# Context-chunk loads moved from the sync queue to the scalar queue, with the scalar engine's early-phase order rearranged

A Trainium2 kernel in raw Bass, reviewed for correctness before it was run.

## The reference

~~~python
import numpy as np
import jax
import jax.numpy as jnp
def _softmax(x, axis=-1):
    return jax.nn.softmax(x, axis=axis)
def _gelu(x):
    return jax.nn.gelu(x, approximate=True)
def _silu(x):
    return jax.nn.silu(x)
def _sigmoid(x):
    return jax.nn.sigmoid(x)
def _layernorm(x, axis=-1, eps=1e-05):
    m = jnp.mean(x, axis=axis, keepdims=True)
    v = jnp.var(x, axis=axis, keepdims=True)
    return (x - m) / jnp.sqrt(v + eps)
def _scatter_add(tgt, idx, src, axis=0):
    return tgt.at[idx].add(src)
def _segment_sum(src, seg, n):
    return jax.ops.segment_sum(src, seg, n)
kernel_name = 'mk_xattn_seq_d1_seqx_r8_61e8bb'
def setup_inputs(seed: int=0):
    np.random.seed(seed)
    _w = jnp.asarray
    def _rec_inputs():
        import jax
        import jax.numpy as jnp
        _rk = jax.random.key(seed)
        x = 7.22e-05 + 1 * jax.random.normal(jax.random.fold_in(_rk, 1), (8, 256, 256), jnp.float32)
        _lenS = 256 - jax.random.randint(jax.random.fold_in(_rk, 7), (8,), 0, max(1, 256 // 4) + 1, jnp.int32)
        _lenS2 = 1601 - jax.random.randint(jax.random.fold_in(_rk, 8), (8,), 0, max(1, 1601 // 4) + 1, jnp.int32)
        _ctx_2048P = jax.random.normal(jax.random.fold_in(_rk, 11), (8, 16, 256), jnp.float32)
        _ctx_2048c = jax.random.dirichlet(jax.random.fold_in(_rk, 511), 0.3 * jnp.ones((16,), jnp.float32), (8, 1601))
        _ctx_2048t = jnp.einsum('bsk,bkd->bsd', _ctx_2048c, _ctx_2048P)
        _ctx_2048t = _ctx_2048t * jax.lax.rsqrt(jnp.mean(jnp.square(_ctx_2048t)) + 1e-12) * 0.953939
        ctx_2048 = 2.81802e-05 + 1.00001 * (_ctx_2048t + 0.3 * jax.random.normal(jax.random.fold_in(_rk, 611), (8, 1601, 256), jnp.float32))
        _validS = jnp.arange(256)[None, :] < _lenS[:, None]
        _validS2 = jnp.arange(1601)[None, :] < _lenS2[:, None]
        _causal = jnp.tril(jnp.ones((256, 256), dtype=bool))
        mask_BxS2_bf1 = jnp.ones((8, 1601), dtype=bool)
        return (x, ctx_2048, mask_BxS2_bf1)
    x, ctx_2048, mask_BxS2_bf1 = _rec_inputs()
    def _L0_xattn_setup():
        import jax, jax.numpy as jnp
        import numpy as np
        D = 256
        H = 16
        HD = D // H
        INNER = 4 * D
        EPS = 1e-05
        def layer_norm(x, w, b):
            mu = jnp.mean(x, axis=-1, keepdims=True)
            var = jnp.mean(jnp.square(x - mu), axis=-1, keepdims=True)
            return (x - mu) * jax.lax.rsqrt(var + EPS) * w + b
        key = jax.random.key(seed)
        ks = jax.random.split(key, 12)
        B, LQ, LK = (4, 128, 256)
        std = 0.02
        inp = {'hidden_states': jax.random.normal(ks[0], (B, LQ, D), jnp.float32), 'encoder_hidden_states': jax.random.normal(ks[1], (B, LK, D), jnp.float32), 'encoder_attention_mask': jnp.ones((B, LK), dtype=bool), 'ln1_w': jnp.ones((D,), jnp.float32), 'ln1_b': jnp.zeros((D,), jnp.float32), 'q_w': jax.random.normal(ks[2], (D, D), jnp.float32) * std, 'q_b': jnp.zeros((D,), jnp.float32), 'k_w': jax.random.normal(ks[3], (D, D), jnp.float32) * std, 'k_b': jnp.zeros((D,), jnp.float32), 'v_w': jax.random.normal(ks[4], (D, D), jnp.float32) * std, 'v_b': jnp.zeros((D,), jnp.float32), 'cproj_w': jax.random.normal(ks[5], (D, D), jnp.float32) * std, 'cproj_b': jnp.zeros((D,), jnp.float32), 'ln2_w': jnp.ones((D,), jnp.float32), 'ln2_b': jnp.zeros((D,), jnp.float32), 'fc_w': jax.random.normal(ks[6], (D, INNER), jnp.float32) * std, 'fc_b': jnp.zeros((INNER,), jnp.float32), 'proj_w': jax.random.normal(ks[7], (INNER, D), jnp.float32) * std, 'proj_b': jnp.zeros((D,), jnp.float32)}
        return inp
    _L0_xattn_all = _L0_xattn_setup()
    _L0_xattn_in = {k: v for k, v in _L0_xattn_all.items() if k in ('ln1_w', 'ln1_b', 'q_w', 'q_b', 'k_w', 'k_b', 'v_w', 'v_b', 'cproj_w', 'cproj_b', 'ln2_w', 'ln2_b', 'fc_w', 'fc_b', 'proj_w', 'proj_b')}
    del _L0_xattn_all
    return {'x': x, 'ctx_2048': ctx_2048, 'mask_BxS2_bf1': mask_BxS2_bf1, 'L0_xattn_ln1_w': _L0_xattn_in['ln1_w'], 'L0_xattn_ln1_b': _L0_xattn_in['ln1_b'], 'L0_xattn_q_w': _L0_xattn_in['q_w'], 'L0_xattn_q_b': _L0_xattn_in['q_b'], 'L0_xattn_k_w': _L0_xattn_in['k_w'], 'L0_xattn_k_b': _L0_xattn_in['k_b'], 'L0_xattn_v_w': _L0_xattn_in['v_w'], 'L0_xattn_v_b': _L0_xattn_in['v_b'], 'L0_xattn_cproj_w': _L0_xattn_in['cproj_w'], 'L0_xattn_cproj_b': _L0_xattn_in['cproj_b'], 'L0_xattn_ln2_w': _L0_xattn_in['ln2_w'], 'L0_xattn_ln2_b': _L0_xattn_in['ln2_b'], 'L0_xattn_fc_w': _L0_xattn_in['fc_w'], 'L0_xattn_fc_b': _L0_xattn_in['fc_b'], 'L0_xattn_proj_w': _L0_xattn_in['proj_w'], 'L0_xattn_proj_b': _L0_xattn_in['proj_b']}
def reference(x, ctx_2048, mask_BxS2_bf1, L0_xattn_ln1_w, L0_xattn_ln1_b, L0_xattn_q_w, L0_xattn_q_b, L0_xattn_k_w, L0_xattn_k_b, L0_xattn_v_w, L0_xattn_v_b, L0_xattn_cproj_w, L0_xattn_cproj_b, L0_xattn_ln2_w, L0_xattn_ln2_b, L0_xattn_fc_w, L0_xattn_fc_b, L0_xattn_proj_w, L0_xattn_proj_b):
    import jax
    import jax.numpy as jnp
    def _L0_xattn_ref(hidden_states, encoder_hidden_states, encoder_attention_mask, ln1_w, ln1_b, q_w, q_b, k_w, k_b, v_w, v_b, cproj_w, cproj_b, ln2_w, ln2_b, fc_w, fc_b, proj_w, proj_b):
        import jax, jax.numpy as jnp
        import numpy as np
        D = 256
        H = 16
        HD = D // H
        INNER = 4 * D
        EPS = 1e-05
        def layer_norm(x, w, b):
            mu = jnp.mean(x, axis=-1, keepdims=True)
            var = jnp.mean(jnp.square(x - mu), axis=-1, keepdims=True)
            return (x - mu) * jax.lax.rsqrt(var + EPS) * w + b
        B, LQ, _ = hidden_states.shape
        LK = encoder_hidden_states.shape[1]
        residual = hidden_states
        x = layer_norm(hidden_states, ln1_w, ln1_b)
        q = (x @ q_w + q_b).reshape(B, LQ, H, HD).transpose(0, 2, 1, 3)
        k = (encoder_hidden_states @ k_w + k_b).reshape(B, LK, H, HD).transpose(0, 2, 1, 3)
        v = (encoder_hidden_states @ v_w + v_b).reshape(B, LK, H, HD).transpose(0, 2, 1, 3)
        scale = 1.0 / np.sqrt(HD).astype(np.float32)
        scores = jnp.einsum('bhqd,bhkd->bhqk', q, k) * scale
        mask = encoder_attention_mask[:, None, None, :]
        mask_value = jnp.finfo(scores.dtype).min
        scores = jnp.where(mask, scores, mask_value)
        attn = jax.nn.softmax(scores, axis=-1)
        out = jnp.einsum('bhqk,bhkd->bhqd', attn, v)
        out = out.transpose(0, 2, 1, 3).reshape(B, LQ, D)
        out = out @ cproj_w + cproj_b
        hidden = out + residual
        residual = hidden
        y = layer_norm(hidden, ln2_w, ln2_b)
        y = jax.nn.gelu(y @ fc_w + fc_b, approximate=True)
        y = y @ proj_w + proj_b
        return residual + y
    x = _L0_xattn_ref(x, ctx_2048, mask_BxS2_bf1, L0_xattn_ln1_w, L0_xattn_ln1_b, L0_xattn_q_w, L0_xattn_q_b, L0_xattn_k_w, L0_xattn_k_b, L0_xattn_v_w, L0_xattn_v_b, L0_xattn_cproj_w, L0_xattn_cproj_b, L0_xattn_ln2_w, L0_xattn_ln2_b, L0_xattn_fc_w, L0_xattn_fc_b, L0_xattn_proj_w, L0_xattn_proj_b)
    return x
_drawn_inputs = setup_inputs
def setup_inputs(seed=0):
    import zlib
    import numpy as np
    out = dict(_drawn_inputs(seed))
    spreads = {'L0_xattn_ln1_w': (1.0, 0.6),
     'L0_xattn_ln1_b': (0.0, 0.8),
     'L0_xattn_q_b': (0.0, 0.8),
     'L0_xattn_k_b': (0.0, 0.8),
     'L0_xattn_v_b': (0.0, 0.1),
     'L0_xattn_cproj_b': (0.0, 0.1),
     'L0_xattn_ln2_w': (1.0, 0.6),
     'L0_xattn_ln2_b': (0.0, 0.735),
     'L0_xattn_fc_b': (0.0, 0.1),
     'L0_xattn_proj_b': (0.0, 0.1)}
    factors = {'L0_xattn_q_w': 8.0, 'L0_xattn_k_w': 8.0}
    for name, (base, spread) in spreads.items():
        noise = np.random.default_rng([zlib.crc32(name.encode()), seed]).standard_normal(out[name].shape)
        drawn = base * np.exp(spread * noise) if base else spread * noise
        out[name] = jnp.asarray(drawn.astype(out[name].dtype))
    for name, factor in factors.items():
        out[name] = (out[name] * factor).astype(out[name].dtype)
    return out
~~~

## The kernel before

This version passed the check below.

Parts that the change does not touch are left out, as marked.

~~~python
from contextlib import ExitStack
import numpy as np
import concourse.bass as bass
from concourse import mybir
F32 = mybir.dt.float32
F32R = mybir.dt.float32r
BF16 = mybir.dt.bfloat16
U8 = mybir.dt.uint8
I32 = mybir.dt.int32
ALU = mybir.AluOpType
ACT = mybir.ActivationFunctionType
AX = mybir.AxisListType
P = 128
B, LQ, LK, D = 8, 256, 1601, 256
H, HD = 16, 16
INNER = 4 * D
KC = D // P
TOK = B * LQ // P
QT = LQ // P
KT = -(-LK // P)
KP = KT * P
TAIL = LK - (KT - 1) * P
HG = 4
SLOTS = H // HG
HM = P // HD
VW = HD + 1
NT = [3, 3, 3, 4]
CH = len(NT)
T0 = [sum(NT[:c]) for c in range(CH)]
NK = [min(LK, (T0[c] + NT[c]) * P) - T0[c] * P for c in range(CH)]
NKE = [n + n % 2 for n in NK]
NKM = max(NKE)
QSTACK = ((0, 3), (3, 2), (5, 1))
ROWS = 6 * HD
MASKROW, MAXROW = ROWS, ROWS + 1
KROWS = ROWS + 4
SCALE = 1.0 / float(np.sqrt(HD))
EPS = 1e-5
MASKED = 1e30
LARGE = 1e30
TG = 512
NTG = B * LQ // TG
TT = TG // P
NI = INNER // P
QG = HG * LQ
PBUF = 4
LAG = 2
MAXSTEPS = [1, 3, 5, 7]
OPENSTEPS = [5, 6, 7, 9]
class Section:
    pass
BLOCKKEYS = [[(q * 256, q, 0, 256) for q in range(QT)]]
ALLKEYS = [[(0, q, k, min(401, LK - k))] for q in range(QT) for k in range(0, LK, 401)]
def build(nc, x, ctx_t, mask, w_kv, w_qc, fc, pj, cols, rows, ident, out):
    stack = ExitStack()
    with stack:
        def sb(name, shape, dt, where=stack):
            return where.enter_context(nc.sbuf_tensor(name, shape, dt))
        def sem(name):
            return stack.enter_context(nc.semaphore(name))
        k_scr = nc.dram_tensor("k_scr", [B, 2, 3, P, KP], BF16).ap()
        v_scr = nc.dram_tensor("v_scr", [B, SLOTS, P, KT * HG * VW], F32).ap()
        q_scr = nc.dram_tensor("q_scr", [B, 2, 3, P, LQ], BF16).ap()
        mask_scr = nc.dram_tensor("mask_scr", [B, LK], BF16).ap()
        some_scr = nc.dram_tensor("some_scr", [1, B], F32).ap()
        S = stack.enter_context(nc.psum_tensor("S", [P, 4, 512], F32))
        O = stack.enter_context(nc.psum_tensor("O", [P, 2, 512], F32))
        MB = stack.enter_context(nc.psum_tensor("MB", [P, 512], F32))
        XB = stack.enter_context(nc.psum_tensor("XB", [P, 512], F32))
# ... lines 70 to 96 left out
        w_lo = sb("w_lo", [P, 2, KC, D], F32R, early)
        cT = sb("cT", [P, 2, KC, NKM], F32, early)
        c_hi = sb("c_hi", [P, CH, KC, NKM], F32R, early)
        c_lo = sb("c_lo", [P, CH, KC, NKM], F32R, early)
# ... lines 101 to 142 left out
        cols_in, rows_in, wkv_in, wqc_in, idn_in, x_in, xrest_in, mask_in = map(
            sem, ("cols_in", "rows_in", "wkv_in", "wqc_in", "idn_in", "x_in", "xrest_in", "mask_in"))
        ctx_in = [sem(f"ctx_in{c}") for c in range(CH)]
        k_out = [sem(f"k_out{i}") for i in range(2)]
        v_out = [sem(f"v_out{i}") for i in range(2)]
# ... lines 148 to 151 left out
        pads_set, w_split, mask_steps = map(sem, ("pads_set", "w_split", "mask_steps"))
        hi_done, lo_done = sem("hi_done"), sem("lo_done")
        k_ready, kh_done, kres_done, km_done, kl_done = map(
            sem, ("k_ready", "kh_done", "kres_done", "km_done", "kl_done"))
# ... lines 156 to 167 left out
        KRES0 = 4
        V0 = 4
        KL0 = OUT0 = 1
        QF0 = 1
        EXP0 = 2
        O0 = 2
        ONE = 1
        def section(name, maxima):
            s = Section()
            s.maxima = maxima
            s.uses = HG * len(maxima) + 1
            s.slot_in = [sem(f"{name}_slot_in{i}") for i in range(SLOTS)]
            s.mrow_in = [sem(f"{name}_mrow_in{i}") for i in range(SLOTS)]
            s.scores_done = sem(f"{name}_scores_done")
            s.exp_done = sem(f"{name}_exp_done")
            s.o_ready = sem(f"{name}_o_ready")
            s.o_taken = sem(f"{name}_o_taken")
            s.max_ready = sem(f"{name}_max_ready")
            s.max_taken = sem(f"{name}_max_taken")
            s.mx_done = sem(f"{name}_mx_done")
            s.m_steps = sem(f"{name}_m_steps")
            s.mrow_done = sem(f"{name}_mrow_done")
            s.x_ready = sem(f"{name}_x_ready")
            s.x_taken = sem(f"{name}_x_taken")
            s.rec_done = sem(f"{name}_rec_done")
            s.h_steps = sem(f"{name}_h_steps")
            s.var_done = sem(f"{name}_var_done")
            s.root_done = sem(f"{name}_root_done")
            s.rstd_steps = sem(f"{name}_rstd_steps")
            s.yn0_done = sem(f"{name}_yn0_done")
            return s
        XU = SLOTS + 2
        LNVAR = 2 * QT + 1
        LNSTEPS = LNVAR + 5
        HEAD = TOK - QT
        first = section("first", BLOCKKEYS)
        whole = section("whole", ALLKEYS)
        def failed(eng):
            eng.wait_ge(flag_done, 1)
            return eng.If(eng.value_load(flag[0:1, 0:1], min_val=0, max_val=1) < 1)
        block = stack.enter_context(nc.Block())
        def v_bank(kt):
            return (O[:, 0, :], O[:, 1, :], MB[:, :], XB[:, :])[kt % 4]
        @block.sync
        def _(sp):
            def load_ctx(b, c):
                sp.dma_start(cT[:, c % 2, :, 0:NK[c]], ctx_t[bass.ds(b, 1), :, :, T0[c] * P:T0[c] * P + NK[c]]
                             .rearrange("o k p t -> p (o k) t")).then_inc(ctx_in[c], 16)
            def store_kv(b, c):
                i, t, n = c % 2, T0[c] * P, NK[c]
                sp.wait_ge(kl_done, KL0 + 2 * (CH * b + c + 1))
                for mt in range(2):
                    sp.dma_start(k_scr[bass.ds(b, 1), mt, :, :, t:t + n].rearrange("o r p t -> p (o r) t"),
                                 kpart[:, i, mt, :, 0:n]).then_inc(k_out[i], 16)
                sp.wait_ge(v_done, V0 + KT * b + T0[c] + NT[c])
                sp.dma_start(v_scr[bass.ds(b, 1), :, :, T0[c] * HG * VW:(T0[c] + NT[c]) * HG * VW]
                             .rearrange("o s p w -> p (o s) w"),
                             vst[:, i, :, 0:NT[c], :].rearrange("p s t w -> p s (t w)")).then_inc(v_out[i], 16)
            sp.sem_inc(q_out, OUT0)
            for i in range(2):
                sp.sem_inc(k_out[i], OUT0)
                sp.sem_inc(v_out[i], OUT0)
            for s_ in (first, whole):
                for s in range(SLOTS):
                    sp.sem_inc(s_.mrow_in[s], ONE)
            sp.dma_start(w_raw[:], w_kv).then_inc(wkv_in, 16)
            load_ctx(0, 0)
            load_ctx(0, 1)
            sp.dma_start(xs[:, 0:QT, :], x[0:QT].rearrange("n p d -> p n d")).then_inc(x_in, 16)
            sp.dma_start(w_qc_s[:], w_qc).then_inc(wqc_in, 16)
            sp.wait_ge(mask_steps, 4)
            sp.dma_start(mask_scr, mk_b[:]).then_inc(mask_out, 16)
            sp.dma_start(some_scr.rearrange("o b -> b o"), some_b[:, 1:2]).then_inc(some_out, 16)
            sp.wait_ge(some_out, 16)
            sp.dma_start(some[:], some_scr[0].partition_broadcast(P)).then_inc(some_in, 16)
            sp.wait_ge(pads_set, 5)
            sp.dma_start(kst[MAXROW:MAXROW + 3, :, :, :].rearrange("p s h t -> p (s h) t"),
                         ones[:].unsqueeze(1).broadcast_to([3, H, KP])).then_inc(ones_in, 16)
            sp.dma_start(qst[MASKROW:MASKROW + 1, :, :, :].rearrange("p s h t -> p (s h) t"),
                         ones[0:1, 0:LQ].unsqueeze(1).broadcast_to([1, H, LQ])).then_inc(ones_in, 16)
            sp.dma_start(xs[:, QT:TOK, :], x[QT:TOK].rearrange("n p d -> p n d")).then_inc(xrest_in, 16)
            def store_q(b):
                for mt in range(2):
                    sp.wait_ge(ql_done, 2 * b + mt + 1)
                    sp.dma_start(q_scr[bass.ds(b, 1), mt].rearrange("o r p q -> p (o r) q"),
                                 qpart[:, mt, :, :]).then_inc(q_out, 16)
            def advance(b, c):
                sp.wait_ge(lo_done, CH * b + c + 1)
                load_ctx(b if c < 2 else b + 1, (c + 2) % CH)
                store_kv(b, c)
            def all_out(batches):
                for i in range(2):
                    sp.wait_ge(k_out[i], OUT0 + 16 * 2 * batches * CH // 2)
                    sp.wait_ge(v_out[i], OUT0 + 16 * batches * CH // 2)
                sp.wait_ge(q_out, OUT0 + 16 * 2 * batches)
            with sp.Fori(0, B - 2) as b:
                for c in range(CH):
                    advance(b, c)
                store_q(b)
            def fill_kv(s_, b, s):
                rows_of = k_scr[bass.ds(b, 1), s // 2].rearrange("o r (d h) t -> (o r d) h t", h=HM)[
                    :, HG * (s % 2):HG * (s % 2) + HG, 0:LK]
                for r0, parts in ((0, 3), (3 * HD, 2), (5 * HD, 1)):
                    sp.dma_start(kst[r0:r0 + parts * HD, s, :, 0:LK], rows_of[0:parts * HD]
                                 ).then_inc(s_.slot_in[s], 16)
                sp.dma_start(kst[MASKROW:MASKROW + 1, s, :, 0:LK],
                             mask_scr[bass.ds(b, 1), :].unsqueeze(1).broadcast_to([1, HG, LK])
                             ).then_inc(s_.slot_in[s], 16)
                sp.dma_start(vsl[:, s, :, :].rearrange("p t w -> p (t w)"),
                             v_scr[bass.ds(b, 1), s].rearrange("o p w -> (o p) w")).then_inc(s_.slot_in[s], 16)
            def fill_q(s_, b, s):
                for part, (g0, ng) in enumerate(QSTACK):
                    sp.dma_start(qst[g0 * HD:(g0 + ng) * HD, s, :, :].rearrange("p h q -> p (h q)"),
                                 q_scr[bass.ds(b, 1), s // 2, part].rearrange("o (d h) q -> o d (h q)", h=HM)[
                                     :, :, QG * (s % 2):QG * (s % 2) + QG].broadcast_to([ng, HD, QG])
                                 ).then_inc(s_.slot_in[s], 16)
            all_out(B - 2)
            sp.wait_ge(mask_out, 16)
            sp.wait_ge(ones_in, 32)
            for c in range(CH):
                advance(B - 2, c)
                if c == 0:
                    fill_kv(first, 0, 0)
                    fill_q(first, 0, 0)
            store_q(B - 2)
            for c in range(CH):
                if c < 2:
                    advance(B - 1, c)
                else:
                    store_kv(B - 1, c)
                if c == 0:
                    fill_kv(first, 0, 1)
                    fill_q(first, 0, 1)
            def send_rows(s_, b, s):
                sp.wait_ge(s_.mrow_done, SLOTS * b + s + 1)
                for part in range(3):
                    r = MAXROW + part
                    sp.dma_start(qst[r:r + 1, s, :, :], mrow[:, s % 2, part, :]).then_inc(s_.mrow_in[s], 16)
            def attention(s_, b, start, final):
                for s in range(SLOTS):
                    if s == 0 or not final:
                        sp.wait_ge(s_.o_ready, ONE + SLOTS * b + s)
                        fill_kv(s_, b if s == 0 else b + 1, (s + 3) % SLOTS)
                        fill_q(s_, b if s == 0 else b + 1, (s + 3) % SLOTS)
                    if start and s == 0:
                        send_rows(s_, b, 1)
                    if s < 2 or not final:
                        send_rows(s_, b if s < 2 else b + 1, (s + 2) % SLOTS)
            send_rows(first, 0, 0)
            store_q(B - 1)
            fill_kv(first, 0, 2)
            fill_q(first, 0, 2)
            all_out(B)
            attention(first, 0, True, False)
            sp.dma_start(fc_raw[:], fc).then_inc(mlpw_in, 16)
            sp.dma_start(pj_raw[:], pj).then_inc(mlpw_in, 16)
            with sp.Fori(1, B - 1) as b:
                attention(first, b, False, False)
            attention(first, B - 1, False, True)
            with failed(sp):
                with sp.Fori(0, B) as b:
                    sp.wait_ge(whole.o_ready, ONE + SLOTS * b)
                    for s in range(SLOTS - 1):
                        fill_kv(whole, b, s)
                        fill_q(whole, b, s)
                    send_rows(whole, b, 0)
                    attention(whole, b, True, True)
            for t in range(TOK):
                sp.wait_ge(ob_done, t + 1)
                sp.dma_start(out[t * P:(t + 1) * P, :], ob[:, t % 2, :]).then_inc(out_done[t % 2], 16)
            for i in range(2):
                sp.wait_ge(out_done[i], 16 * TOK // 2)
        @block.gpsimd
        def _(pool):
            nc.gpsimd.memset(ones[:], 1.0).then_inc(pads_set, 1)
            nc.gpsimd.memset(cT[:, 1, :, NK[-1]:NKM], 0.0).then_inc(pads_set, 1)
            nc.gpsimd.memset(vst[:], 1.0).then_inc(pads_set, 1)
            pool.wait_ge(pads_set, 3)
            nc.gpsimd.memset(vst[64:P, 1, :, NT[-1] - 1, :], 0.0).then_inc(pads_set, 1)
            pool.wait_ge(pads_set, 4)
            nc.gpsimd.memset(kst[:, :, :, LK:KP], 0.0).then_inc(pads_set, 1)
            pool.wait_ge(pads_set, 5)
            nc.gpsimd.memset(vst[64:TAIL, 1, :, NT[-1] - 1, :], 1.0).then_inc(pads_set, 1)
            with pool.Fori(0, B) as b:
                for c in range(CH):
                    pool.wait_ge(hi_done, CH * b + c + 1)
                    n = NKE[c]
                    nc.gpsimd.tensor_tensor(c_lo[:, c, :, 0:n], cT[:, c % 2, :, 0:n], c_hi[:, c, :, 0:n].bitcast(F32),
                                            ALU.subtract).then_inc(lo_done, 1)
            pool.wait_ge(rows_in, 16)
            pool.wait_ge(xn_done, B)
            nc.gpsimd.tensor_tensor(xs[:], xs[:], bc_s.unsqueeze(1).broadcast_to([P, TOK, D]),
                                    ALU.add).then_inc(xb_done, 1)
            pool.wait_ge(mlpw_in, 32)
            nc.gpsimd.tensor_copy(fc_hi[:], fc_raw[:]).then_inc(mlpw_hi, 1)
            nc.gpsimd.tensor_copy(pj_hi[:], pj_raw[:]).then_inc(mlpw_hi, 1)
            pool.wait_ge(mlpw_hi, 2)
            nc.gpsimd.tensor_tensor(fc_lo[:], fc_raw[:], fc_hi[:].bitcast(F32), ALU.subtract).then_inc(mlpw_lo, 1)
            nc.gpsimd.tensor_tensor(pj_lo[:], pj_raw[:], pj_hi[:].bitcast(F32), ALU.subtract).then_inc(mlpw_lo, 1)
            for c in range(NTG):
                pool.wait_ge(yhi_done, c + 1)
                if c >= 2:
                    pool.wait_ge(fc_ready, NI * (c - 1))
                nc.gpsimd.tensor_tensor(y_lo[:, c % 2], yT[:, c % 2], y_hi[:, c % 2].bitcast(F32),
                                        ALU.subtract).then_inc(ylo_done, 1)
        @block.scalar
        def _(act):
            act.dma_start(mk_u[:], mask).then_inc(mask_in, 16)
            act.dma_start(cols_s[:], cols).then_inc(cols_in, 16)
            act.dma_start(rows_s[:], rows.partition_broadcast(P)).then_inc(rows_in, 16)
            act.dma_start(idn[:], ident).then_inc(idn_in, 16)
            def high(b, c):
                act.wait_ge(ctx_in[c], 16 * (b + 1))
                if not isinstance(b, int) or b > 0:
                    act.wait_ge(v_ready, KT * (b - 1) + T0[c] + NT[c])
                nc.scalar.activation(c_hi[:, c, :, 0:NKE[c]], cT[:, c % 2, :, 0:NKE[c]], ACT.Copy
                                     ).then_inc(hi_done, 1)
            def k_parts(b, c):
                i, n = c % 2, NK[c]
                act.wait_ge(k_out[i], OUT0 + 16 * 2 * (2 * b + c // 2))
                for mt in range(2):
                    j = 2 * c + mt
                    act.wait_ge(k_ready, 2 * CH * b + j + 1)
                    nc.scalar.activation(kpart[:, i, mt, 0, 0:n], S[:, j % 4, 0:n], ACT.Identity,
                                         bias=bk_s[:, mt:mt + 1]).then_inc(kh_done, 1)
                if c == CH - 1:
                    x_t(b)
                for mt in range(2):
                    act.wait_ge(kres_done, KRES0 + 2 * (CH * b + c) + mt + 1)
                    nc.scalar.activation(kpart[:, i, mt, 1, 0:n], kres[:, mt, 0:n], ACT.Copy).then_inc(km_done, 1)
            def x_t(b):
                act.wait_ge(xt_ready, b + 1)
                for k in range(KC):
                    nc.scalar.activation(xT[:, k, :], S[:, 0, k * LQ:(k + 1) * LQ], ACT.Identity,
                                         bias=ln1_b[:, k:k + 1], scale=ln1_w[:, k:k + 1]).then_inc(xt_done, 1)
            def q_parts(b):
                act.wait_ge(q_out, OUT0 + 16 * 2 * b)
                for mt in range(2):
                    act.wait_ge(qf_done, QF0 + 2 * b + mt + 1)
                    nc.scalar.activation(qpart[:, mt, 0, :], qf[:, mt, :], ACT.Copy).then_inc(qh_done, 1)
                for mt in range(2):
                    act.wait_ge(qres_done, 2 * b + mt + 1)
                    nc.scalar.activation(qpart[:, mt, 1, :], qres[:, mt, :], ACT.Copy).then_inc(qm_done, 1)
            def x_root(b):
                act.wait_ge(ln_steps, LNSTEPS * b + LNVAR)
                nc.scalar.activation(xrs[:, 1, :], xrs[:, 0, :], ACT.Sqrt).then_inc(root_done, 1)
            act.wait_ge(cols_in, 16)
            act.wait_ge(pads_set, 6)
            for c in range(2):
                high(0, c)
            for c in range(2):
                high(0, c + 2)
                k_parts(0, c)
            with act.Fori(0, B - 1) as b:
                x_root(b)
                for c in range(2):
                    high(b + 1, c)
                    k_parts(b, c + 2)
                q_parts(b)
                for c in range(2):
                    high(b + 1, c + 2)
                    k_parts(b + 1, c)
            x_root(B - 1)
            for c in range(2, CH):
                k_parts(B - 1, c)
            q_parts(B - 1)
            assert PBUF >= LAG + 2 and (SLOTS * KT) % PBUF == 0 and (SLOTS * KT) % 2 == 0
            def attention(s_, b):
                for n in range(SLOTS * KT):
                    act.wait_ge(s_.scores_done, SLOTS * KT * b + n + 1)
                    nc.scalar.activation(pr[:, n % PBUF, :], S[:, 2 * (n % 2):2 * (n % 2) + 2, :]
                                         .rearrange("p a n -> p (a n)"), ACT.Exp).then_inc(s_.exp_done, 1)
            def root(s_, i, t0, t1):
                act.wait_ge(s_.var_done, i + 1)
                nc.scalar.activation(rs[:, 1, t0:t1], rs[:, 0, t0:t1], ACT.Sqrt).then_inc(s_.root_done, 1)
            act.sem_inc(first.exp_done, EXP0)
            act.sem_inc(whole.exp_done, EXP0)
            with act.Fori(0, B) as b:
                attention(first, b)
            root(first, 0, 0, TOK - QT)
            root(first, 1, TOK - QT, TOK)
            with failed(act):
                with act.Fori(0, B) as b:
                    attention(whole, b)
                root(whole, 0, 0, TOK)
            def y_t(c):
                for k in range(KC):
                    act.wait_ge(yt_ready, KC * c + k + 1)
                    if c >= 2:
                        act.wait_ge(ylo_done, c - 1)
                    nc.scalar.activation(yT[:, c % 2, k, :], (MB, XB)[k][:, :], ACT.Identity,
                                         bias=ln2_b[:, k:k + 1], scale=ln2_w[:, k:k + 1]).then_inc(yt_done, 1)
            act.wait_ge(mlpw_lo, 2)
            y_t(0)
            for c in range(NTG):
                for i in range(NI):
                    j = NI * c + i
                    act.wait_ge(fc_ready, j + 1)
                    if j >= 2:
                        act.wait_ge(glo_done, j - 1)
                    nc.scalar.activation(g[:, j % 2, :], S[:, j % 4, :], ACT.Gelu_apprx_tanh,
                                         bias=fcb_s[:, i:i + 1]).then_inc(g_done, 1)
                    if i == 4 and c + 1 < NTG:
                        y_t(c + 1)
        @block.vector
        def _(dve):
            dve.sem_inc(kres_done, KRES0)
            dve.sem_inc(kl_done, KL0)
# ... lines 476 to 491 left out
            nc.vector.tensor_scalar(mk_b[:], mk_f[:], some_b[:, 0:1], MASKED, ALU.subtract, ALU.mult
                                    ).then_inc(mask_steps, 1)
            nc.vector.tensor_scalar(some_b[:, 1:2], some_b[:, 0:1], SCALE, None, ALU.mult).then_inc(mask_steps, 1)
            def k_rest(b, c):
                i, n = c % 2, NK[c]
                dve.wait_ge(kl_done, KL0 + 2 * (CH * b + c))
                for mt in range(2):
# ... lines 499 to 503 left out
            def k_low(b, c):
                i, n = c % 2, NK[c]
                for mt in range(2):
                    dve.wait_ge(km_done, 2 * (CH * b + c) + mt + 1)
                    nc.vector.tensor_tensor(kpart[:, i, mt, 2, 0:n], kres[:, mt, 0:n], kpart[:, i, mt, 1, 0:n],
                                            ALU.subtract).then_inc(kl_done, 1)
            def v_tiles(b, c):
                dve.wait_ge(v_out[c % 2], OUT0 + 16 * (2 * b + c // 2))
                for t in range(NT[c]):
                    kt = T0[c] + t
                    m = TAIL if kt == KT - 1 else P
                    dve.wait_ge(v_ready, KT * b + kt + 1)
                    if c == CH - 1 and t == NT[c] - 1:
                        q_full(b)
                    nc.vector.tensor_tensor(
# ... lines 519 to 533 left out
            def x_sums(b):
# ... lines 535 to 537 left out
                for q in range(QT):
                    nc.vector.bn_stats(xst[:, q, :], xs[:, bass.ds(QT * b + q, 1), :]).then_inc(ln_steps, 1)
            def x_moments(b):
                for q in range(QT):
                    nc.vector.bn_aggr(xmv[:, q, :], xst[:, q, :]).then_inc(ln_steps, 1)
                dve.wait_ge(ln_steps, LNSTEPS * b + 2 * QT)
                nc.vector.tensor_scalar(xrs[:, 0, :], xmv[:, :, 1], EPS, None, ALU.add).then_inc(ln_steps, 1)
            def x_normalise(b):
                newton([xrs[:, i, :] for i in range(4)], ln_steps, LNSTEPS * b + LNVAR, root_done, b + 1)
                for q in range(QT):
                    last = nc.vector.tensor_scalar(xn[:, q, :], xs[:, bass.ds(QT * b + q, 1), :].rearrange("p o d -> p (o d)"),
                                                   xmv[:, q, 0:1], xrs[:, 2, q:q + 1], ALU.subtract, ALU.mult)
                last.then_inc(xn_done, 1)
            def q_full(b):
                dve.wait_ge(some_in, 16)
                dve.wait_ge(q_ready, b + 1)
                for mt in range(2):
                    nc.vector.tensor_scalar(qf[:, mt, :], S[:, 1, mt * LQ:(mt + 1) * LQ], bq_s[:, mt:mt + 1],
                                            some[:, bass.ds(b, 1)], ALU.add, ALU.mult).then_inc(qf_done, 1)
            def q_rest(b):
                for mt in range(2):
# ... lines 559 to 568 left out
            def batch(b, final):
                for c in range(CH):
                    opening = final and c == CH - 1
                    k_rest(b, c)
                    if c == 1:
# ... lines 574 to 592 left out
            def variances(s_, t0, t1, steps):
                dve.wait_ge(s_.rstd_steps, steps)
                nc.vector.tensor_scalar(rs[:, 0, t0:t1], mv2[:, t0:t1, 1], EPS, None, ALU.add).then_inc(s_.var_done, 1)
            def normalise(dst, src, mv, t, done, read):
                if t >= 2:
# ... lines 598 to 602 left out
            def maxima_of(s_, n, s, h):
                for i, products in enumerate(s_.maxima):
                    use = s_.uses * n + h * len(s_.maxima) + i
                    dve.wait_ge(s_.max_ready, use + 1)
                    if s_ is first:
                        nc.vector.tensor_reduce(mx[:, s % 2, :, h], MB[:, :].rearrange("p (q k) -> p q k", q=QT),
                                                AX.X, ALU.max, negate=True).then_inc(s_.max_taken, 1)
                    else:
                        _, q, k, w = products[0]
                        nc.vector.tensor_reduce(mxp[:, q, h, i % 4:i % 4 + 1], MB[:, 0:w], AX.X, ALU.max
                                                ).then_inc(s_.max_taken, 1)
                if s_ is whole and h == HG - 1:
                    dve.wait_ge(s_.max_taken, ONE + s_.uses * n + HG * len(s_.maxima))
                    nc.vector.tensor_reduce(mx[:, s % 2], mxp[:], AX.X, ALU.max, negate=True
                                            ).then_inc(s_.mx_done, 1)
            def max_rows(s_, n, b, s):
                dve.wait_ge(s_.max_ready, s_.uses * (n + 1))
                dve.wait_ge(s_.mrow_in[(s + 2) % SLOTS], ONE + 16 * 3 * (b if s < 2 else b + 1))
                hi, mi, lo = (mrow[:, s % 2, part, :] for part in range(3))
                nc.vector.tensor_copy(hi, MB[0:HG, 0:LQ]).then_inc(s_.m_steps, 1)
# ... lines 623 to 647 left out
            def hidden(s_, b):
                dve.wait_ge(s_.x_ready, XU * b + SLOTS + 2)
                rows_ = bass.ds(QT * b, QT)
                nc.vector.tensor_tensor(hid[:, rows_, :], XB[:, :].rearrange("p (q d) -> p q d", q=QT),
                                        xs[:, rows_, :], ALU.add).then_inc(s_.x_taken, 1)
                dve.wait_ge(s_.x_taken, ONE + XU * (b + 1))
                for q in range(QT):
                    last = nc.vector.bn_stats(st[:, bass.ds(QT * b + q, 1), :], hid[:, bass.ds(QT * b + q, 1), :])
                last.then_inc(s_.h_steps, 1)
            def attention(s_, b, start, final):
                for s in range(SLOTS):
                    n = SLOTS * b + s
                    b2 = b if s < 2 else b + 1
                    s2 = (s + 2) % SLOTS
                    before = not (start and s == 0)
                    ahead = s < 2 or not final
                    if start and s == 0:
                        prepare(s_, b, 1)
                    if ahead:
# ... lines 667 to 671 left out
                    if before:
                        divide(s_, b if s else b - 1, n - 1, (s - 1) % SLOTS)
                    if ahead:
                        maxima_of(s_, n + 2, s2, 2)
                        maxima_of(s_, n + 2, s2, 3)
                    if before and s == 0:
                        take_att_t(s_, b - 1)
                    if ahead:
                        max_rows(s_, n + 2, b2, s2)
                    if before and s == 0:
                        hidden(s_, b - 1)
            def finish(s_, b):
# ... lines 684 to 737 left out
            for c in range(NTG):
                for i in range(NI):
# ... lines 740 to 743 left out
                    nc.vector.tensor_tensor(g_lo[:, i, :], g[:, j % 2, :], g_hi[:, i, :].bitcast(F32), ALU.subtract
                                            ).then_inc(glo_done, 1)
                    if i == 1 and c + 1 < NTG:
                        normalise(yn, hid, mv2, c + 1, yn_done, yt_ready)
                    if i == 6 and c + 1 < NTG:
                        y_high(c + 1)
                for t in range(TT):
# ... lines 751 to 759 left out
        def _(pe):
# ... lines 761 to 765 left out
            def batch(b, final):
                for c in range(CH):
                    opening = final and c == CH - 1
                    n = NKE[c]
                    pe.wait_ge(lo_done, CH * b + c + 1)
                    for mt in range(2):
                        j = 2 * c + mt
# ... lines 773 to 794 left out
                    for t in range(NT[c]):
                        kt = T0[c] + t
                        m = TAIL if kt == KT - 1 else P
                        if kt == KT - 1:
                            pe.wait_ge(wqc_in, 16)
# ... lines 800 to 806 left out
                            last.then_inc(q_ready, 1)
                        pe.wait_ge(v_done, KT * b + (V0 if kt == 0 else kt if kt < 4 else kt + 1))
                        cut = slice(t * P, t * P + m)
                        product3(v_bank(kt)[0:m, 0:D], [(c_hi[:, c, k, cut], c_lo[:, c, k, cut]) for k in range(KC)],
                                 [(w_hi[:, 1, k, :], w_lo[:, 1, k, :]) for k in range(KC)]).then_inc(v_ready, 1)
                        if opening and t == 0:
                            maxima_of(first, 0, 0, 0, 3)
                            max_rows(first, 0, 0)
                            pe.wait_ge(first.max_taken, ONE + first.uses)
            def turn(dst, src, t, normed, taken, ready):
                for i in range(TT):
                    pe.wait_ge(normed, TT * max(t - 1, 0) + i + 1)
                    for k in range(KC):
                        if t >= 1 and i == 0:
                            pe.wait_ge(taken, KC * (t - 1) + k + 1)
                        last = nc.tensor.transpose(dst[k][:, i * P:(i + 1) * P],
# ... lines 823 to 881 left out
            def attention(s_, b, start, final):
                for s in range(SLOTS):
                    n = SLOTS * b + s
                    b2 = b if s < 2 else b + 1
                    s2 = (s + 2) % SLOTS
                    before = not (start and s == 0)
                    ahead = s < 2 or not final
                    opening = start and s == 0
                    steps, rows_step = (OPENSTEPS, KT - 2) if opening else (MAXSTEPS, 9)
                    for kt in range(KT):
                        scores(s_, b, s, kt)
                        if opening and kt < HG:
                            maxima_of(s_, n + 1, b, 1, kt)
                        if opening and kt == HG:
                            max_rows(s_, n + 1, 1)
                        if ahead and kt in steps:
                            maxima_of(s_, n + 2, b2, s2, steps.index(kt))
                        if before and kt == 4:
                            turn_o(s_, b if s else b - 1, n - 1, (s - 1) % SLOTS)
                        if before and s == 0 and kt == 8:
                            turn_att(s_, b - 1)
                        if ahead and kt == rows_step:
                            max_rows(s_, n + 2, s2)
                        if before and s == 0 and kt == 11:
                            project(s_, b - 1)
                        if kt >= LAG:
                            values(s_, b, s, kt - LAG)
                        elif before:
                            values(s_, b if s else b - 1, (s - 1) % SLOTS, KT + kt - LAG)
            def finish(s_, b):
                for kt in range(KT - LAG, KT):
# ... lines 913 to 951 left out
            for c in range(NTG):
                pe.wait_ge(ylo_done, c + 1)
                for i in range(NI):
# ... lines 955 to 958 left out
                    product3(S[:, j % 4, :], [(fc_hi[:, k, cut], fc_lo[:, k, cut]) for k in range(KC)],
                             [(y_hi[:, c % 2, k, :], y_lo[:, c % 2, k, :]) for k in range(KC)]).then_inc(fc_ready, 1)
                    if i == 3 and c + 1 < NTG:
                        turn((MB[:, :], XB[:, :]), yn, c + 1, yn_done, yt_done, yt_ready)
                for t in range(TT):
# ... lines 964 to 966 left out
                    for i in range(NI):
# ... lines 968 to 970 left out
                        for m, (w, v) in enumerate(((g_hi, pj_hi), (g_hi, pj_lo), (g_lo, pj_hi))):
                            last = nc.tensor.matmul(O[:, n % 2, 0:D], w[:, i, cut], v[:, i, :],
                                                    start=i == 0 and m == 0, stop=i == NI - 1 and m == 2)
                    last.then_inc(pj_ready, 1)
def kernel(x, ctx_2048, mask_BxS2_bf1, **w):
# ... lines 976 to 985 left out
    arrays = {
        "x": con(np.asarray(x).reshape(TOK, P, D)),
        "ctx_t": con(np.asarray(ctx_2048).transpose(0, 2, 1).reshape(B, KC, P, LK)),
        "mask": con(np.asarray(mask_BxS2_bf1)).view(np.uint8),
        "w_kv": con(np.stack([chunks(by_width(w["k_w"])), chunks(w["v_w"])], 1)),
# ... lines 991 to 999 left out
    aps = {n: nc.dram_tensor(f"in_{n}", a.shape, mybir.dt.from_np(a.dtype), kind="ExternalInput").ap()
           for n, a in arrays.items()}
    out = nc.dram_tensor("out", [B * LQ, D], F32, kind="ExternalOutput").ap()
# ... lines 1003 to 1006 left out
~~~

## The change

The context chunks feeding the K and V projections were loaded by the sync engine, which had to wait for each chunk's low part and then queued the load among its K and V stores. The change lets the scalar engine issue each reload of the two-slot `cT` buffer, right after the first K evacuation of the chunk that last used the slot. The `high` conversion of a chunk moves to just after the `k_parts` call that starts its load. After its opening loads the sync engine's early phase is left with stores and fills, so a context reload no longer queues behind the stores on that engine.

~~~diff
--- before.py
+++ after.py
@@ -207,13 +207,13 @@
             return eng.If(eng.value_load(flag[0:1, 0:1], min_val=0, max_val=1) < 1)
         block = stack.enter_context(nc.Block())
         def v_bank(kt):
             return (O[:, 0, :], O[:, 1, :], MB[:, :], XB[:, :])[kt % 4]
+        def load_ctx(eng, b, c):
+            eng.dma_start(cT[:, c % 2, :, 0:NK[c]], ctx_t[bass.ds(b, 1), :, :, T0[c] * P:T0[c] * P + NK[c]]
+                          .rearrange("o k p t -> p (o k) t")).then_inc(ctx_in[c], 16)
         @block.sync
         def _(sp):
-            def load_ctx(b, c):
-                sp.dma_start(cT[:, c % 2, :, 0:NK[c]], ctx_t[bass.ds(b, 1), :, :, T0[c] * P:T0[c] * P + NK[c]]
-                             .rearrange("o k p t -> p (o k) t")).then_inc(ctx_in[c], 16)
             def store_kv(b, c):
                 i, t, n = c % 2, T0[c] * P, NK[c]
                 sp.wait_ge(kl_done, KL0 + 2 * (CH * b + c + 1))
                 for mt in range(2):
@@ -230,10 +230,10 @@
             for s_ in (first, whole):
                 for s in range(SLOTS):
                     sp.sem_inc(s_.mrow_in[s], ONE)
             sp.dma_start(w_raw[:], w_kv).then_inc(wkv_in, 16)
-            load_ctx(0, 0)
-            load_ctx(0, 1)
+            load_ctx(sp, 0, 0)
+            load_ctx(sp, 0, 1)
             sp.dma_start(xs[:, 0:QT, :], x[0:QT].rearrange("n p d -> p n d")).then_inc(x_in, 16)
             sp.dma_start(w_qc_s[:], w_qc).then_inc(wqc_in, 16)
             sp.wait_ge(mask_steps, 4)
             sp.dma_start(mask_scr, mk_b[:]).then_inc(mask_out, 16)
@@ -250,20 +250,16 @@
                 for mt in range(2):
                     sp.wait_ge(ql_done, 2 * b + mt + 1)
                     sp.dma_start(q_scr[bass.ds(b, 1), mt].rearrange("o r p q -> p (o r) q"),
                                  qpart[:, mt, :, :]).then_inc(q_out, 16)
-            def advance(b, c):
-                sp.wait_ge(lo_done, CH * b + c + 1)
-                load_ctx(b if c < 2 else b + 1, (c + 2) % CH)
-                store_kv(b, c)
             def all_out(batches):
                 for i in range(2):
                     sp.wait_ge(k_out[i], OUT0 + 16 * 2 * batches * CH // 2)
                     sp.wait_ge(v_out[i], OUT0 + 16 * batches * CH // 2)
                 sp.wait_ge(q_out, OUT0 + 16 * 2 * batches)
             with sp.Fori(0, B - 2) as b:
                 for c in range(CH):
-                    advance(b, c)
+                    store_kv(b, c)
                 store_q(b)
             def fill_kv(s_, b, s):
                 rows_of = k_scr[bass.ds(b, 1), s // 2].rearrange("o r (d h) t -> (o r d) h t", h=HM)[
                     :, HG * (s % 2):HG * (s % 2) + HG, 0:LK]
@@ -284,18 +280,15 @@
             all_out(B - 2)
             sp.wait_ge(mask_out, 16)
             sp.wait_ge(ones_in, 32)
             for c in range(CH):
-                advance(B - 2, c)
+                store_kv(B - 2, c)
                 if c == 0:
                     fill_kv(first, 0, 0)
                     fill_q(first, 0, 0)
             store_q(B - 2)
             for c in range(CH):
-                if c < 2:
-                    advance(B - 1, c)
-                else:
-                    store_kv(B - 1, c)
+                store_kv(B - 1, c)
                 if c == 0:
                     fill_kv(first, 0, 1)
                     fill_q(first, 0, 1)
             def send_rows(s_, b, s):
@@ -381,16 +374,18 @@
                 if not isinstance(b, int) or b > 0:
                     act.wait_ge(v_ready, KT * (b - 1) + T0[c] + NT[c])
                 nc.scalar.activation(c_hi[:, c, :, 0:NKE[c]], cT[:, c % 2, :, 0:NKE[c]], ACT.Copy
                                      ).then_inc(hi_done, 1)
-            def k_parts(b, c):
+            def k_parts(b, c, load):
                 i, n = c % 2, NK[c]
                 act.wait_ge(k_out[i], OUT0 + 16 * 2 * (2 * b + c // 2))
                 for mt in range(2):
                     j = 2 * c + mt
                     act.wait_ge(k_ready, 2 * CH * b + j + 1)
                     nc.scalar.activation(kpart[:, i, mt, 0, 0:n], S[:, j % 4, 0:n], ACT.Identity,
                                          bias=bk_s[:, mt:mt + 1]).then_inc(kh_done, 1)
+                    if mt == 0 and load:
+                        load_ctx(act, *load)
                 if c == CH - 1:
                     x_t(b)
                 for mt in range(2):
                     act.wait_ge(kres_done, KRES0 + 2 * (CH * b + c) + mt + 1)
@@ -412,25 +407,28 @@
                 act.wait_ge(ln_steps, LNSTEPS * b + LNVAR)
                 nc.scalar.activation(xrs[:, 1, :], xrs[:, 0, :], ACT.Sqrt).then_inc(root_done, 1)
             act.wait_ge(cols_in, 16)
             act.wait_ge(pads_set, 6)
-            for c in range(2):
-                high(0, c)
-            for c in range(2):
-                high(0, c + 2)
-                k_parts(0, c)
+            high(0, 0)
+            high(0, 1)
+            k_parts(0, 0, (0, 2))
+            high(0, 2)
+            k_parts(0, 1, (0, 3))
+            high(0, 3)
             with act.Fori(0, B - 1) as b:
                 x_root(b)
-                for c in range(2):
-                    high(b + 1, c)
-                    k_parts(b, c + 2)
+                k_parts(b, 2, (b + 1, 0))
+                high(b + 1, 0)
+                k_parts(b, 3, (b + 1, 1))
+                high(b + 1, 1)
                 q_parts(b)
-                for c in range(2):
-                    high(b + 1, c + 2)
-                    k_parts(b + 1, c)
+                k_parts(b + 1, 0, (b + 1, 2))
+                high(b + 1, 2)
+                k_parts(b + 1, 1, (b + 1, 3))
+                high(b + 1, 3)
             x_root(B - 1)
             for c in range(2, CH):
-                k_parts(B - 1, c)
+                k_parts(B - 1, c, None)
             q_parts(B - 1)
             assert PBUF >= LAG + 2 and (SLOTS * KT) % PBUF == 0 and (SLOTS * KT) % 2 == 0
             def attention(s_, b):
                 for n in range(SLOTS * KT):
~~~

## The check

The check is the build for the chip, then a run in the instruction-level simulator with its race detector on. The run must end, and the outputs must be finite and agree with the reference within bounds. The ways it can end:

A. it passes
B. a data race: two accesses to the same memory (SBUF, PSUM or DRAM) that nothing orders, a PSUM bank conflict among them
C. a semaphore race: a wait that different increments can meet, or an increment or clear that is not ordered with a wait and can change what the wait sees
D. deadlock or hang: instructions wait on each other for ever, whether the build finds the cycle, the simulator stops, or the run times out
E. NaN or inf turns up in an output or on the way
F. wrong values: finite, but they differ from the reference by more than the check allows
G. a read of memory that was never written or still holds another tile's data, or an access out of bounds
H. the build refuses the kernel: no space, an operand or instruction that the hardware rules do not allow, or a check of the builder such as low-precision accumulation
I. the chip stops the program with an error

## The review, before the run

**Reuse of `cT` (highest risk).** `cT[:, c % 2]` has two readers, `high` on ScalarE and the `c_lo` subtraction on GpSimd. The old code ordered a reload with `sp.wait_ge(lo_done, CH * b + c + 1)`, and that line is gone.

The new load follows `act.wait_ge(k_ready, 2 * CH * b + j + 1)` with j = 2c. PE reaches that product only after `pe.wait_ge(lo_done, CH * b + c + 1)`. Pool reaches that subtraction only after `hi_done` for the same chunk. So `k_ready` implies that both readers of chunk c have finished. The wait stands before the load in ACT's stream, so the load cannot be issued early.

**Slot mapping.** The pairs are (b,0)→(b,2), (b,1)→(b,3), (b,2)→(b+1,0) and (b,3)→(b+1,1). Each keeps parity, so the slot overwritten is the one just released. The last two calls pass `None`, so nothing past batch 7 is loaded. The largest index is b+1 = 7, from `Fori(0, B - 1)`.

**Counts on `ctx_in`.**
- `ctx_in[0]` and `ctx_in[1]` get 16 from SP's opening loads, then 16 per ACT loop trip. Before `high(b+1, c)` they hold 16(b+2), exactly what it waits for.
- `ctx_in[2]` and `ctx_in[3]` get 16 from the preamble calls and 16 per trip, with the same result. All four end at 128.
- Two of these semaphores now have increments from two queues. ACT passes `wait_ge(ctx_in[c], 16)` in `high(0, c)` before it issues its own load on that semaphore, so at most one increment is in flight and no wait is ambiguous.

**Deadlock.** ACT now runs high(0,0), high(0,1), kp(0,0), high(0,2), kp(0,1), high(0,3). Each trip is then x_root(b), kp(b,2), high(b+1,0), kp(b,3), high(b+1,1), q_parts(b), kp(b+1,0), high(b+1,2), kp(b+1,1), high(b+1,3).
- Every kp(b,c) comes after high(b,c), and every high(b,c) after the call that issues its load.
- The highs stay in Pool's order of (b,c).
- The `v_ready` wait in `high(b+1,0)` is already met. PE issues K(b,2) after V(b,0) and V(b,1), and kp(b,2) has waited for K(b,2). The other three follow the same way.
- `x_root`, `k_parts`, `x_t` and `q_parts` keep their relative order, so the handshakes with VectorE over `kres`, `qf` and `ln_steps` are unchanged.

**Orderings SP lost with `lo_done`.** SP also reads `vst`, whose last memset is the sixth `pads_set` step, while SP waits only for 5. The path still exists: `act.wait_ge(pads_set, 6)` precedes high(0,0), then `hi_done`, `lo_done`, `v_ready` and `v_done`, which `store_kv` waits for. Later buffers that may reuse the early memory are behind the last `kl_done` and `v_done` waits, which themselves follow the last `lo_done` through PE.

**Uninitialised reads.** NK is 384, 384, 384, 449 and NKE[3] is 450. Column 449 of slot 1 is zeroed by Pool, and no load writes it, since the longest covers 0:449. Chunks 0 to 2 read only the 384 loaded columns.

**PSUM and `c_hi`.** Moving a high later only adds predecessors to it. The waits that guard `S`, `kpart` and `c_hi` are the same lines as before.

**Build.** The load uses the same access pattern with another issuing engine, and ACT already issues DMAs. The Trainium skill's DMA page places plain copies from SP and ACT alike on hardware descriptor generation. A `b + 1` dynamic slice is already used in SP's loops. `if mt == 0 and load` tests a Python tuple or `None`, so no register is evaluated.

**Numerics.** The arithmetic is unchanged.

The place that deserves the least trust is the indirect release of `cT` through PE's `k_ready`, because no direct wait on Pool's read remains. The chain closes with visible lines, apart from the omitted PE lines that increment `k_ready`.

Chances: A 90%, B 3%, C 2%, D 2%, E 0.5%, F 0.5%, G 0.5%, H 1%, I 0.5%.

Forecast: A

## The result

The version passed the check.

## An earlier try

An earlier version of this change deadlocked:

~~~text
DeadlockException: Deadlock detected!
simulate(): machine quiescent with 23 timeline(s) still parked — deadlock:
  core 0 I-1649: parked on SemWait { wait: SyncWait { sync_type: semaphore, id: 130, ant_name: Some("kh_done"), wait_mode: sem_ge_imm, wait_value: Some(1), wait_reg: None }, receive_overhead_ns: 7 }
  core 0 I-1651: parked on DeviceAcquire { device: Engine { engine: DVE, component: WAIT_STAGE }, role: OTHER, parts: DeviceParts { mask: 65535, mode: 0 } }
  core 0 I-1653: parked on DeviceAcquire { device: Engine { engine: DVE, component: WAIT_STAGE }, role: OTHER, parts: DeviceParts { mask: 65535, mode: 0 } }
  core 0 I-1655: parked on DeviceAcquire { device: Engine { engine: DVE, component: WAIT_STAGE }, role: OTHER, parts: DeviceParts { mask: 65535, mode: 0 } }
  core 0 I-1657: parked on DeviceAcquire { device: Engine { engine: DVE, component: WAIT_STAGE }, role: OTHER, parts: DeviceParts { mask: 65535, mode: 0 } }
  core 0 I-3687: parked on DeviceAcquire { device: Engine { engine: PE, component: WAIT_STAGE }, role: OTHER, parts: DeviceParts { mask: 65535, mode: 0 } }
[cut]
~~~

From that version to this one:

~~~diff
--- before.py
+++ after.py
@@ -402,32 +402,35 @@
                     nc.scalar.activation(qpart[:, mt, 0, :], qf[:, mt, :], ACT.Copy).then_inc(qh_done, 1)
                 for mt in range(2):
                     act.wait_ge(qres_done, 2 * b + mt + 1)
                     nc.scalar.activation(qpart[:, mt, 1, :], qres[:, mt, :], ACT.Copy).then_inc(qm_done, 1)
             def x_root(b):
                 act.wait_ge(ln_steps, LNSTEPS * b + LNVAR)
                 nc.scalar.activation(xrs[:, 1, :], xrs[:, 0, :], ACT.Sqrt).then_inc(root_done, 1)
             act.wait_ge(cols_in, 16)
             act.wait_ge(pads_set, 6)
-            for c in range(2):
-                high(0, c)
-            for c in range(2):
-                high(0, c + 2)
-                k_parts(0, c, (0, c + 2))
+            high(0, 0)
+            high(0, 1)
+            k_parts(0, 0, (0, 2))
+            high(0, 2)
+            k_parts(0, 1, (0, 3))
+            high(0, 3)
             with act.Fori(0, B - 1) as b:
                 x_root(b)
-                for c in range(2):
-                    high(b + 1, c)
-                    k_parts(b, c + 2, (b + 1, c))
+                k_parts(b, 2, (b + 1, 0))
+                high(b + 1, 0)
+                k_parts(b, 3, (b + 1, 1))
+                high(b + 1, 1)
                 q_parts(b)
-                for c in range(2):
-                    high(b + 1, c + 2)
-                    k_parts(b + 1, c, (b + 1, c + 2))
+                k_parts(b + 1, 0, (b + 1, 2))
+                high(b + 1, 2)
+                k_parts(b + 1, 1, (b + 1, 3))
+                high(b + 1, 3)
             x_root(B - 1)
             for c in range(2, CH):
                 k_parts(B - 1, c, None)
             q_parts(B - 1)
             assert PBUF >= LAG + 2 and (SLOTS * KT) % PBUF == 0 and (SLOTS * KT) % 2 == 0
             def attention(s_, b):
                 for n in range(SLOTS * KT):
                     act.wait_ge(s_.scores_done, SLOTS * KT * b + n + 1)
                     nc.scalar.activation(pr[:, n % PBUF, :], S[:, 2 * (n % 2):2 * (n % 2) + 2, :]
~~~

## Why

**The earlier try and the passing version differ only in ACT's call order.** Its preamble ran `high(0, c + 2)` and then `k_parts(0, c, (0, c + 2))`. On trip c = 0 that puts `high(0, 2)` first. Its `act.wait_ge(ctx_in[c], 16 * (b + 1))` needs `ctx_in[2]` at 16. The first increment that can supply it comes from the load inside `k_parts(0, 0, (0, 2))`, the next call in the same in-order stream. ACT is both waiter and holder, with the wait in front.

The tool text fits. An instruction is parked on `kh_done` with `wait_value: Some(1)`, so not even the first `kh_done` of `k_parts(0, 0, ...)` had arrived. Four printed instructions queue behind it at VectorE's wait stage. ACT's own parked line is not among the printed ones, so the self-wait is read from the code. Both pairs in the earlier loop body had the same inversion, but the run never got that far.

**The passing order.** Each `high` now follows the call that issues its load: `k_parts(0, 0, (0, 2))` then `high(0, 2)`, and `k_parts(b, 2, (b + 1, 0))` then `high(b + 1, 0)`. The version before the change could run `high` ahead of `k_parts`, because SP issued the load after its `lo_done` wait and the stores queued before it, none of which needed that `k_parts` call.

The reordering also lets `k_parts` run before a `high` that used to precede it. Its writes to `kpart` keep the `k_out` wait and its reads of `S` keep the `k_ready` wait, and the race detector found nothing that it had needed from that `high`.

**Overwriting `cT`.** The slot's last readers are `high` on ACT and the `c_lo` subtraction on Pool.
- Pool increments `lo_done` after its read.
- PE waits at `pe.wait_ge(lo_done, CH * b + c + 1)` before the K product of chunk c.
- ACT waits at `act.wait_ge(k_ready, 2 * CH * b + j + 1)` before `load_ctx(act, *load)`.

SP's removed wait on `lo_done` is thus replaced by a path through PE. The race detector passed it. Issuing the load ahead of the `k_ready` wait would let it overwrite a slot Pool may still be reading (not run). A pair of the wrong parity, such as `k_parts(b, 2, (b + 1, 1))`, could overwrite the other slot before its release (not run).

**Counts.** `ctx_in[0]` and `ctx_in[1]` start with one SP load each. `ctx_in[2]` and `ctx_in[3]` start with one ACT load each in the preamble. Each of the seven trips of `act.Fori(0, B - 1)` adds 16 to all four. Before `high(b + 1, c)` the total is 16(b + 2), as the wait asks, and each ends at 128. The second load on a semaphore is issued only after `high` has met the first one's 16, so no two loads on it are in flight. The last `k_parts(B - 1, c, None)` calls load nothing.

**The `v_ready` waits in `high`.** `high(b + 1, 0)` needs the V tiles of chunk (b, 0). PE issues K of chunk (b, 2) after those tiles, and ACT has already waited for that K in `k_parts(b, 2, ...)`. The other three cases have the same form, so no cycle forms there.

**What is not settled.** The PE lines that increment `k_ready`, and VectorE's wait on `kh_done`, are left out above. Their placement is inferred from the passing run. No timing is printed, so the gain in speed is unknown.

## On a chip

The pass does not show whether issuing the loads from ACT saves time; nothing shown measures that. On data arrival, the skill's DMA page says that only the full increment of 16 means a transfer has landed, and it advises one semaphore per in-flight slot. By the code, each `ctx_in[c]` has one load in flight and is waited for in full, but no chip run is shown.

## The review in hindsight

The forecast was right. The deciding step was "Every kp(b,c) comes after high(b,c), and every high(b,c) after the call that issues its load." The earlier try broke exactly that condition and deadlocked, so this was the check that separated the two versions. The release argument for `cT`, through `lo_done`, PE and `k_ready`, also matches the clean race-detector result.

There is one small gap. "Moving a high later only adds predecessors to it" covers only one side of the swap. `k_parts` moved earlier relative to `high`, so it lost a predecessor. The review noted that the guarding waits are the same lines, but did not ask whether `k_parts` had leaned on the `high` in front of it. The printed `k_out`, `k_ready`, `kres_done` and `xt_ready` waits, with the clean race-detector run, indicate that it had not.

The review named the indirect release of `cT` as the place to trust least. The fault that had occurred in this change was instead in ACT's call order, which the review had checked and closed.

## What to carry to other kernels

When a load moves onto the engine that consumes it, list that engine's stream in order and check that every wait that needs a load's increment comes after the instruction that issues that load. A loop that was legal while another engine issued the load can make the consumer wait for itself, as the earlier try did. When a direct wait on a reader is dropped, name each link of the path that replaces it, then recount every load semaphore, so that waits get full increments, with one transfer in flight or with the wait taking the total of those in flight.
